# A change to a kernel

A Trainium2 kernel in raw Bass. Each change is traced through the code before it is run; then its result is given, and at the end why.

## The inputs

From the reference program:

~~~python
kernel_name = 'mk_gnn_resnorm_d1_gnn_r8_8cd8c2'
_drawn_inputs = setup_inputs
def setup_inputs(seed: int=0):
    np.random.seed(seed)
    _w = jnp.asarray
    def _rec_inputs():
        import jax
        import jax.numpy as jnp
        _gk = jax.random.key(seed)
        x = -0.000202 + 1 * jax.random.normal(jax.random.fold_in(_gk, 1), (6250, 128), jnp.float32)
        _s = jax.random.randint(jax.random.fold_in(_gk, 2), (100000,), 0, 6250, jnp.int32)
        _d = jax.random.randint(jax.random.fold_in(_gk, 3), (100000,), 0, 6250, jnp.int32)
        _loop = jnp.arange(6250, dtype=jnp.int32)
        src = jnp.concatenate([_s, _d, _loop])
        dst = jnp.concatenate([_d, _s, _loop])
        _o = jnp.argsort(dst, stable=True)
        src = src[_o]
        dst = dst[_o]
        edge_attr_128 = -6.47781e-05 + 0.999943 * jax.random.normal(jax.random.fold_in(_gk, 11), (206250, 128), jnp.float32)
        return (x, src, dst, edge_attr_128)
    x, src, dst, edge_attr_128 = _rec_inputs()
    def _L0_gnn_setup():
        import jax, jax.numpy as jnp
        import numpy as np
        N_NODES = 6250
        N_EDGES = 200000
        F = 128
        UNITS = 128
        def leaky_relu2(x):
            return jnp.where(x > 0, x, 0.2 * x)
        def glorot(key, shape):
            lim = np.sqrt(6.0 / (shape[0] + shape[1]))
            return jax.random.uniform(key, shape, jnp.float32, -lim, lim)
        key = jax.random.key(seed)
        ks = jax.random.split(key, 8)
        node = jax.random.normal(ks[0], (N_NODES, F), jnp.float32)
        edge = jax.random.normal(ks[1], (N_EDGES, F), jnp.float32)
        edge_index = jax.random.randint(ks[2], (N_EDGES, 2), 0, N_NODES, jnp.int64)
        W_lin = glorot(ks[3], (F, UNITS))
        b_lin = jnp.zeros((UNITS,), jnp.float32)
        W_att = glorot(ks[4], (2 * F, UNITS))
        b_att = jnp.zeros((UNITS,), jnp.float32)
        w_alpha = glorot(ks[5], (UNITS, 1))
        return {'node': node, 'edge': edge, 'edge_index': edge_index, 'W_lin': W_lin, 'b_lin': b_lin, 'W_att': W_att, 'b_att': b_att, 'w_alpha': w_alpha}
    _L0_gnn_all = _L0_gnn_setup()
    _L0_gnn_in = {k: v for k, v in _L0_gnn_all.items() if k in ('W_lin', 'b_lin', 'W_att', 'b_att', 'w_alpha')}
    del _L0_gnn_all
    return {'x': x, 'src': src, 'dst': dst, 'edge_attr_128': edge_attr_128, 'L0_gnn_W_lin': _L0_gnn_in['W_lin'], 'L0_gnn_b_lin': _L0_gnn_in['b_lin'], 'L0_gnn_W_att': _L0_gnn_in['W_att'], 'L0_gnn_b_att': _L0_gnn_in['b_att'], 'L0_gnn_w_alpha': _L0_gnn_in['w_alpha']}
def setup_inputs(seed=0):
    import zlib
    import numpy as np
    out = dict(_drawn_inputs(seed))
    spreads = {'L0_gnn_b_lin': (0.0, 0.1), 'L0_gnn_b_att': (0.0, 0.8)}
    factors = {}
    for name, (base, spread) in spreads.items():
        noise = np.random.default_rng([zlib.crc32(name.encode()), seed]).standard_normal(out[name].shape)
        drawn = base * np.exp(spread * noise) if base else spread * noise
        out[name] = jnp.asarray(drawn.astype(out[name].dtype))
    for name, factor in factors.items():
        out[name] = (out[name] * factor).astype(out[name].dtype)
    return out
~~~

## The kernel

This version passes the check below. Parts that the changes do not touch are left out, as marked.

~~~python
from contextlib import ExitStack
import concourse.bass as bass
from concourse import mybir
F32 = mybir.dt.float32
BF16 = mybir.dt.bfloat16
I32 = mybir.dt.int32
ALU = mybir.AluOpType
ACT = mybir.ActivationFunctionType
AX_X = mybir.AxisListType.X
P = 128
BIG = float(2.0 ** 100)
LOW = float(2.0 ** 90)
EPS = 1e-5
SLOPE = 0.2
def gnn_kernel(nc, x, src, dst, w_lin, b_lin, w_att, b_att, w_alpha, out):
    N, F = x.shape
# ... lines 17 to 19 left out
    C = 4
    CHUNK = C * P
    PER = 4
    UNIT = P
    U = 8
    R = 2 * F + 1
    ONES = 2 * F
    W = 512
    PIECE = W // 2
    LOCAL = W.bit_length() - 1
    PHASES = LOCAL + P.bit_length() - 1
    RUNS = 2 * (PHASES - LOCAL)
    UNIT_BITS = UNIT.bit_length() - 1
# ... lines 33 to 36 left out
    SENDER_BITS = 13
    BLOCK_BITS = SENDER_BITS + UNIT_BITS
    MARK = 1 << 30
    OPEN = 3
    SETS = OPEN + 1
# ... lines 42 to 44 left out
    NO = KEPT // PER
    LEFT_ROWS = LEFT * UNIT // W
    FULL_ROWS = P - LEFT_ROWS
    FROM = [0] + [W * P + n * FULL_ROWS * W for n in range(OPEN)]
    E_L = E - FROM[OPEN]
    ROWS_L, REST_L = E_L // W, E_L % W
# ... lines 51 to 53 left out
    NCHS = [NO] * OPEN + [NL]
    BEGIN = [NO * s for s in range(SETS)]
    NCH = sum(NCHS)
# ... lines 57 to 62 left out
    def stages_of(run):
        stages = LOCAL if run % 2 == 0 else (run + 1) // 2
        if run == RUNS - 1:
# ... lines 66 to 68 left out
    for run in range(RUNS):
# ... lines 70 to 73 left out
    PAD_AT, SORTED = ends_in[0], ends_in[-1]
# ... lines 75 to 79 left out
    def run_ends_of(s):
        step = PREPARING + LOCAL * (LOCAL - 1) // 4 + (COUNTING + PADDING if s == OPEN else 0)
        ends = []
        for run in range(RUNS):
# ... lines 84 to 92 left out
    turn_at = {SORT_FROM[s] + run_ends[s][run] + 1: (s, run) for s in range(1, SETS) for run in range(RUNS - 1)}
# ... lines 94 to 110 left out
    entry_at = {BEGIN[s] + 2: s for s in range(OPEN)}
    absent_at = {BEGIN[s] + 4: s for s in range(OPEN)}
    carry_at = {BEGIN[s] + 6: s for s in range(OPEN)}
    GROUPS = PER
    GROUP = KEPT // GROUPS
    boundary_at = {BEGIN[s + 1] - 3: s for s in range(OPEN)}
    group_at = {BEGIN[s] + NO // GROUPS * (g + 1) + 1: (s, g) for s in range(OPEN) for g in range(GROUPS - 1)}
    X_LESS_AT = 100
    assert all(at + U + 2 < BEGIN[s] for at, s in senders_at.items())
    assert all(at < BEGIN[s + 1] - 4 for at, s in group_at.items() for s in [s[0]])
    aside_no = {}
    for name in (("rows", 0), ("before", 0), ("cols", 0)):
        aside_no[name] = len(aside_no) + 1
    for k in range(NCH):
        for kind, at in (("turn", turn_at), ("rows", rows_at), ("before", before_at), ("cols", cols_at),
                         ("totals", {TOTALS_AT: OPEN}), ("absent", absent_at), ("group", group_at)):
            if k in at:
                aside_no[(kind, at[k])] = len(aside_no) + 1
        if k in boundary_at:
            for kind in ("group", "lows", "old"):
                s = boundary_at[k]
# ... lines 132 to 139 stand in the diff
    sorted_dram = [nc.dram_tensor(f"windows{s}", [WINDOWS, UNIT], F32, kind="Internal").ap() for s in range(OPEN)]
    lanes_dram = [nc.dram_tensor(f"lane_list{s}", [P * W], BF16, kind="Internal").ap() for s in range(SETS)]
    with ExitStack() as ctx:
        def sb(name, shape, dt):
            return ctx.enter_context(nc.sbuf_tensor(name, shape, dt))
        def psum(name, shape, dt):
            return ctx.enter_context(nc.psum_tensor(name, shape, dt))
        def sem(name):
            return ctx.enter_context(nc.semaphore(name))
        identf = sb("identf", [P, P], F32)
        identb = sb("identb", [P, P], BF16)
        minusb = sb("minusb", [P, P], BF16)
        onesb = sb("onesb", [P, P], BF16)
        other = sb("other", [P, P], BF16)
        earlier = sb("earlier", [P, P], F32)
        part_f = sb("part_f", [P, 1], F32)
        onesf = sb("onesf", [P, P], F32)
        part_i = sb("part_i", [P, 1], I32)
        bit_i = sb("bit_i", [P, 1], I32)
# ... lines 159 to 168 left out
        sums = sb("sums", [P, NB, F + 1], F32)
        keys_i = sb("keys", [P, 2, W], I32)
        keys = keys_i[:].bitcast(F32)
        rows_of = sb("rows_of", [P, W], F32)
        kept = sb("kept", [P, W], F32)
        columns = sb("columns", [P, W], F32)
        bits = sb("bits", [P, W], I32)
        lane_rows = sb("lane_rows", [P, W], BF16)
        senders = sb("senders", [P, 2, W], I32)
        blocks = sb("blocks", [P, KEPT], I32)
        limits = sb("limits", [P, 2, PER], F32)
        limit_blocks = sb("limit_blocks", [P, 2, PER], I32)
# ... lines 181 to 184 left out
        before = sb("before", [P, 1], F32)
        unmoved = sb("unmoved", [P, PER], F32)
        place_i = sb("place_i", [P, PER], I32)
        window_i = sb("window_i", [P, PER], I32)
        window_no = sb("window_no", [P, PER], F32)
        window_up = sb("window_up", [P, PER], F32)
        firsts = sb("firsts", [P, 2, GROUPS], I32)
        first_blocks = sb("first_blocks", [P, 2, GROUPS], I32)
# ... lines 193 to 198 left out
        lows_T = sb("lows_T", [NB, P], F32)
# ... lines 200 to 203 left out
        left = sb("left", [P, EACH_LEFT], I32)
# ... lines 205 to 209 left out
        block_i = sb("block_i", [P, NB + 1], I32)
# ... lines 211 to 214 left out
        nb_i = sb("nb_i", [P, NB], I32)
# ... lines 216 to 218 left out
        pad_i = sb("pad_i", [P, PC], I32)
        pad_row_bit = sb("pad_row_bit", [P, PC], I32)
        pad_col = sb("pad_col", [P, PC], I32)
        pad_marks = sb("pad_marks", [P, PC], I32)
        pad_up = sb("pad_up", [P, PC], F32)
        pad_turn = sb("pad_turn", [P, PC], F32)
        pad_sign = sb("pad_sign", [P, PC], F32)
        pad_block = sb("pad_block", [P, 2, PC], F32)
        pad_keys = sb("pad_keys", [P, PC], I32)
        pad_out = sb("pad_out", [P, PC], F32)
        packed = sb("packed", [1, NCH], I32)
        lanes_all = sb("lanes_all", [P, LANE_RING, CHUNK], BF16)
# ... lines 231 to 237 stand in the diff
        sloped = sb("sloped", [P, 2, CHUNK], F32)
        growth = sb("growth", [P, 4, PER], F32)
        shrink = sb("shrink", [P, 4, PER], F32)
        spare = sb("spare", [P, 4 * CHUNK], F32)
        recip = sb("recip", [P, NB], F32)
        offset = sb("offset", [P, NB], F32)
        weightsT = spare[:, 0:2 * CHUNK].rearrange("p (s e) -> p s e", s=2)
        weights = spare[:, 2 * CHUNK:4 * CHUNK].rearrange("p (s e) -> p s e", s=2)
        stats = spare[:, 0:6 * NB].rearrange("p (b s) -> p b s", s=6)
        moments = spare[:, 6 * NB:8 * NB].rearrange("p (b s) -> p b s", s=2)
        early = rows[:].rearrange("p u c r -> p (u c r)")
        qv_out = early[:, 0:4 * R].rearrange("p (s n r) -> p s n r", s=2, r=R)
        xT = early[:, 4 * R:4 * R + 8 * P].rearrange("p (s c) -> p s c", s=2)
        elu_work = early[:, 0:NB * F].rearrange("p (b f) -> p b f", f=F)
        turned_ps = psum("turned_ps", [P, 4 * CHUNK], F32)
        aside = turned_ps[:, 0:CHUNK]
        weights_ps = turned_ps[:, CHUNK:2 * CHUNK]
# ... lines 255 to 258 left out
        rows_i = rows_of[:].bitcast(I32)
        kept_i = kept[:].bitcast(I32)
        columns_i = columns[:].bitcast(I32)
        senders_of = senders[:].rearrange("q s (c n) -> q s n c", n=P)
        fresh_at = fresh[:].rearrange("p (u t) -> p u t", t=2)
        new_peaks_at = peaks[:, 2:].rearrange("p (u t) -> p u t", t=2)
        lows_at = lows[:].rearrange("p (u t) -> p u t", t=2)
# ... lines 266 to 288 left out
        turned = sem("turned")
        turn_out = sem("turn_out")
        aside_ps = sem("aside_ps")
        aside_out = sem("aside_out")
        windowed = sem("windowed")
# ... lines 294 to 301 left out
        unpacked = sem("unpacked")
        blocks_ready = sem("blocks_ready")
        cleared = sem("cleared")
        blk_packed = sem("blk_packed")
        fresh_ready = sem("fresh_ready")
        unit_block_ready = sem("unit_block_ready")
        entered = sem("entered")
        lasts_ready = sem("lasts_ready")
        carry_ready = sem("carry_ready")
        xT_ps = sem("xT_ps")
        xT_ready = sem("xT_ready")
        pqv_ps = sem("pqv_ps")
        part_ready = sem("part_ready")
        p_less = sem("p_less")
        qv_ready = sem("qv_ready")
        qv_stored = [sem("qv_stored0"), sem("qv_stored1")]
# ... lines 318 to 324 stand in the diff
        sloped_ready = sem("sloped_ready")
        leaky_ready = sem("leaky_ready")
        masked_done = sem("masked_done")
        unit_low_ready = sem("unit_low_ready")
        new_low_ready = sem("new_low_ready")
        growth_ready = sem("growth_ready")
        weightsT_ready = sem("weightsT_ready")
        weights_done = sem("weights_done")
        weights_ready = sem("weights_ready")
        shrink_ready = sem("shrink_ready")
        low_sums_done = sem("low_sums_done")
        high_sums_done = sem("high_sums_done")
        sums_ready = sem("sums_ready")
# ... lines 338 to 357 left out
        def blocks_of(engine, k, times=1):
# ... lines 359 to 367 left out
        def place(k):
            s = min(k // NO, OPEN)
            return s, k - BEGIN[s]
        block = ctx.enter_context(nc.Block())
        @block.sync
        def _(sp):
            def load_edges(s):
                whole = FULL_ROWS if 0 < s < OPEN else P if s == 0 else ROWS_L
                for side, a in enumerate((src, dst)):
                    sp.dma_start(keys_i[0:whole, side, :],
                                 a[FROM[s]:FROM[s] + whole * W].rearrange("(p c) -> p c", c=W)).then_inc(edges_in[s], 16)
                    if s == OPEN:
                        sp.dma_start(keys_i[ROWS_L:ROWS_L + 1, side, 0:REST_L],
# ... lines 381 to 393 left out
            def read_kept(s):
                sp.wait_ge(scattered, 64 * (s + 1))
                sp.dma_start(kept[0:NO, :], sorted_dram[s][0:KEPT, :].rearrange("(n c) e -> n (c e)", c=PER)).then_inc(kept_in[s], 16)
                sp.dma_start(firsts[0:GROUP, 0, :].bitcast(F32),
                             sorted_dram[s][0:KEPT, 0:1].rearrange("(g m) e -> m (g e)", m=GROUP), allow_slow_non_contiguous=True).then_inc(firsts_in[s], 16)
                following = sorted_dram[s][1:KEPT + 1, 0:1].rearrange("(g m) e -> m (g e)", m=GROUP)
                sp.dma_start(firsts[0:GROUP - 1, 1, :].bitcast(F32), following[0:GROUP - 1, :],
                             allow_slow_non_contiguous=True).then_inc(firsts_in[s], 16)
                sp.dma_start(firsts[GROUP - 1:GROUP, 1, 0:GROUPS - 1].bitcast(F32),
# ... lines 403 to 407 left out
            sp.wait_ge(cleared, 5)
            sp.wait_ge(aside_ps, aside_no["rows", 0])
# ... lines 410 to 412 left out
            def lanes_of(k):
                s, n = place(k)
# ... lines 415 to 421 left out
            def besides(k):
# ... lines 423 to 427 left out
                if k in edges_at:
                    s = edges_at[k]
                    sp.wait_ge(aside_ps, aside_no["rows", s - 1])
# ... lines 431 to 435 left out
                if k in left_at:
                    s = left_at[k]
                    sp.wait_ge(prepared[s], 2)
                    sp.dma_start(keys[LEFT_AT[s]:LEFT_AT[s] + LEFT_ROWS, 0, :],
# ... lines 440 to 448 left out
                if k == PADS_AT + 7:
                    sp.wait_ge(pads_stored, 16)
                    sp.dma_start(keys[PADS_FROM:PADS_FROM + PROWS, PAD_AT, :],
                                 pads_dram[:].rearrange("p c -> (p c)").rearrange("(q w) -> q w", w=W)).then_inc(pads_in, 16)
            for k in range(NCH):
# ... lines 454 to 465 left out
            sp.wait_ge(qv_stored[1], 16 * (PAIRS // 2))
            sp.wait_ge(stored, 16 * (len(BATCHES) + 2))
        @block.gpsimd
        def _(pool):
            g = nc.gpsimd
            g.iota(block_i[:], pattern=[[1, NB + 1]], base=0, channel_multiplier=0).then_inc(consts, 1)
            g.iota(part_i[:], pattern=[[0, 1]], base=0, channel_multiplier=1).then_inc(consts, 1)
            g.iota(pad_i[:], pattern=[[1, PC]], base=0, channel_multiplier=PC).then_inc(consts, 1)
            g.iota(window_i[:], pattern=[[1, PER]], base=0, channel_multiplier=PER).then_inc(consts, 1)
            pool.wait_ge(filled, 7)
            for t, one in ((identf, 1.0), (identb, 1.0), (minusb, -1.0), (other, 0.0)):
                g.affine_select(out=t[:], in_=t[:], compare_op=ALU.not_equal, fill=one, base=0,
# ... lines 478 to 483 stand in the diff
            pool.wait_ge(bias_split, 1)
            for at in (low, high):
                g.tensor_tensor(bias_f[at, :], bias_f[at, :], bias_parts[at, :], ALU.subtract).then_inc(bias_split, 1)
            pool.wait_ge(bias_split, 3)
            for at in (low, high):
                g.tensor_copy(bias_parts[at, :], bias_f[at, :]).then_inc(bias_split, 1)
            pool.wait_ge(bias_split, 5)
            g.tensor_tensor(bias_f[high, :], bias_f[high, :], bias_parts[high, :], ALU.subtract).then_inc(bias_split, 1)
# ... lines 492 to 502 stand in the diff
                pool.nop(nofuse=True)
                for c in range(PER):
                    g.indirect_dma_start(
                        out=sorted_dram[s], out_offset=bass.IndirectOffsetOnAxis(ap=place_i[:, c:c + 1], axis=0),
                        in_=rows_of[:, c * UNIT:(c + 1) * UNIT], in_offset=None,
                    ).then_inc(scattered, 16)
            scatter(0)
            pool.wait_ge(qv_stored[0], 16 * (PAIRS - PAIRS // 2))
# ... lines 511 to 524 stand in the diff
                    scatter(scatter_at[k])
                gather(k)
        @block.scalar
        def _(act):
            a = nc.scalar
            act.wait_ge(filled, 1)
            for part in (0, 32, 64):
                a.dma_start(bias_f[part:part + 1, 0:F], b_att.rearrange("(a d) -> a d", a=1)).then_inc(weights_in, 16)
                a.dma_start(bias_f[part:part + 1, 2 * F:3 * F], b_lin.rearrange("(a d) -> a d", a=1)).then_inc(weights_in, 16)
            a.dma_start(w_row[:], w_alpha.rearrange("d a -> a d").to_broadcast([P, F])).then_inc(weights_in, 16)
            a.dma_start(w_col[:], w_alpha).then_inc(weights_in, 16)
            a.dma_start(w3[:, 0:F], w_att[0:F, :]).then_inc(weights_in, 16)
            a.dma_start(w3[:, F:2 * F], w_att[F:2 * F, :]).then_inc(weights_in, 16)
            a.dma_start(w3[:, 2 * F:3 * F], w_lin).then_inc(weights_in, 16)
            def copy_xT(q):
# ... lines 540 to 543 left out
                a.activation(xT[:, q % 2, 0:n], masked_ps[:, q % 2, 0:n], ACT.Copy).then_inc(xT_ready, 1)
            def copy_part(g, part):
                n = min(2, NB - 2 * g)
                a.activation(p_parts[part][:, 2 * g * F:(2 * g + n) * F].rearrange("p (n f) -> p n f", f=F),
                             pair_ps[g % 2][:, 0:n, 0:F], ACT.Copy).then_inc(part_ready, 1)
            def table_pair(g):
# ... lines 550 to 554 left out
                a.activation(qv_out[:, g % 2, 0:n, 0:ONES], pair_ps[g % 2][:, 0:n, F:3 * F], ACT.Copy).then_inc(qv_ready, 1)
# ... lines 556 to 562 left out
            for g in TABLE_BEFORE:
# ... lines 564 to 572 left out
                same, other_way = (slice(0, 1), slice(1, 2)) if last else (slice(0, 4, 3), slice(1, 3))
                a.activation(outs[:, :, same, :], ins[:, :, same, :], ACT.Identity)
                return a.activation(outs[:, :, other_way, :], ins[:, :, other_way, :], ACT.Identity, scale=-1.0)
            for run in range(RUNS - 1):
                for h in (0, 1):
                    act.wait_ge(turned, 2 * run + h + 1)
                    at = slice(h * PIECE, (h + 1) * PIECE)
                    piece_out(run, turned_ps[:, h * CHUNK:h * CHUNK + PIECE], keys[:, 1 - ends_in[run], at]).then_inc(turn_out, 1)
                for g in TABLE_BEHIND.get(run, []):
                    table_pair(g)
            def aside_copy(name, out, ps, **more):
                act.wait_ge(aside_ps, aside_no[name])
                a.activation(out, ps, ACT.Copy, **more).then_inc(aside_out, 1)
            def rows_out(s):
                if s:
                    act.wait_ge(scattered, 64 * min(s, OPEN))
                aside_copy(("rows", s), rows_of[:], aside)
            def before_out(s):
                aside_copy(("before", s), before[:], aside[:, 0:1])
            def columns_out(s):
                aside_copy(("cols", s), columns[:].rearrange("p (c n) -> p c n", n=P)[:, :, 0:NO],
                           aside.rearrange("p (c n) -> p c n", n=P)[:, :, 0:NO])
            rows_out(0)
# ... lines 596 to 609 stand in the diff
                    act.wait_ge(leaky_ready, k - 1)
                a.activation(sloped[:, k % 2, :], hidden_ps[:, k % 2, :], ACT.Copy, scale=SLOPE).then_inc(sloped_ready, 1)
            def weigh(k):
                if k >= 2:
                    act.wait_ge(weights_done, k - 1)
                act.wait_ge(new_low_ready, k + 1)
                at = place(k)[1] * 2 * PER + 2
                for n in range(PER):
                    unit = slice(n * UNIT, (n + 1) * UNIT)
                    last = a.activation(weightsT[:, k % 2, unit], masked_ps[:, k % 2, unit], ACT.Exp,
                                        bias=peaks[:, at + 2 * n:at + 2 * n + 1])
                last.then_inc(weightsT_ready, 1)
            def lessen(k):
                act.wait_ge(growth_ready, k + 1)
                if k >= 4:
                    act.wait_ge(sums_ready, (k - 3) * PER)
                a.activation(shrink[:, k % 4, :], growth[:, k % 4, :], ACT.Exp, scale=-1.0).then_inc(shrink_ready, 1)
            def copy_weights(k):
                act.wait_ge(weights_done, k + 1)
# ... lines 629 to 636 stand in the diff
                slope(k)
# ... lines 638 to 644 stand in the diff
                if k + 4 < NCH:
                    slope(k + 4)
                if k + 1 < NCH:
# ... lines 648 to 655 stand in the diff
                    s, run = turn_at[k]
                    act.wait_ge(aside_ps, aside_no["turn", (s, run)])
                    piece_out(run, aside, keys[:, 1 - ends_in[run], :]).then_inc(aside_out, 1)
                if k in rows_at:
                    rows_out(rows_at[k])
                if k in before_at:
                    before_out(before_at[k])
                if k in cols_at:
                    columns_out(cols_at[k])
                if k == TOTALS_AT:
                    aside_copy(("totals", OPEN), sign_sums[:], aside[:, 0:NB + 1])
                if k in absent_at:
                    aside_copy(("absent", absent_at[k]), absent[:], aside[0:NB, 0:1], scale=-1.0, bias=1.0)
                if k in group_at:
                    group_out(*group_at[k])
                if k in boundary_at:
                    s = boundary_at[k]
                    group_out(s, GROUPS - 1)
                    aside_copy(("lows", s), lows_T[:], aside[0:NB, 0:P])
                    aside_copy(("old", s), lows_at[:, 0:NCHS[s + 1] * PER, 0], aside[:, 0:NCHS[s + 1] * PER])
# ... lines 676 to 682 left out
                if 0 <= b < NB:
                    at = slice(b, min(b + X_STEP, NB))
                    a.activation(x_sb[:, at, :], x_sb[:, at, :], ACT.Copy, bias=-1.0).then_inc(x_less, 1)
            def group_out(s, g):
                aside_copy(("group", (s, g)), peaks_T[0:GROUP, g, :], aside[0:GROUP, 0:P])
            for k in range(NCH):
                step(k)
            for g in range(SLICES):
                at = slice(g * BY, (g + 1) * BY)
                act.wait_ge(divided, g + 1)
                a.activation(elu_work[:, at, :], sums[:, at, 0:F], ACT.Exp).then_inc(exp_done, 1)
# ... lines 694 to 702 left out
        def _(pe):
# ... lines 704 to 709 left out
            def turn_x(q):
                if q >= 2:
                    pe.wait_ge(xT_ready, q - 1)
                for n in range(min(4, NB - 4 * q)):
                    mm = t.transpose(masked_ps[:, q % 2, n * P:(n + 1) * P], x_sb[:, 4 * q + n, :], identf[:])
                mm.then_inc(xT_ps, 1)
            def project(g):
# ... lines 717 to 720 left out
                for n in range(min(2, NB - 2 * g)):
                    whole = pair_ps[g % 2][:, n, 0:3 * F]
                    at = (2 * g + n) % 4 * P
                    t.matmul(whole, xT[:, g // 2 % 2, at:at + P], w3[:], start=True, stop=False, skip_group_check=True)
                    mm = t.matmul(whole, onesb[:], bias_parts[:], start=False, stop=False, skip_group_check=True)
                mm.then_inc(pqv_ps, 1)
            def lessen_p(g, part):
# ... lines 728 to 730 left out
                for n in range(min(2, NB - 2 * g)):
                    at = (2 * g + n) * F
                    mm = t.matmul(pair_ps[g % 2][:, n, 0:F], minusb[:], p_parts[part][:, at:at + F], start=False,
                                  stop=(part == 1), skip_group_check=True)
                mm.then_inc(p_less, 1)
# ... lines 736 to 744 left out
            for g in TABLE_BEFORE:
                table_pair(g)
            for run in range(RUNS - 1):
                for h in (0, 1):
# ... lines 749 to 751 left out
                    for at in range(0, PIECE, P):
                        mm = t.transpose(turned_ps[:, h * CHUNK + at:h * CHUNK + at + P],
                                         keys[:, ends_in[run], h * PIECE + at:h * PIECE + at + P], identf[:])
                    mm.then_inc(turned, 1)
                for g in TABLE_BEHIND.get(run, []):
                    table_pair(g)
            def aside_free(name):
                pe.wait_ge(aside_out, aside_no[name] - 1)
            def turn_rows(s):
                if s == 0:
                    pe.wait_ge(turn_out, 2 * (RUNS - 1))
                pe.wait_ge(run_done[s], 2 * RUNS + 1 if s == 0 else RUNS)
                aside_free(("rows", s))
                for c in range(C):
                    mm = t.transpose(aside[:, c * P:(c + 1) * P], keys[:, SORTED, c * P:(c + 1) * P], identf[:])
                mm.then_inc(aside_ps, 1)
            def count_before(s):
                pe.wait_ge(windowed, 8 * s + 5)
                aside_free(("before", s))
                t.matmul(aside[:, 0:1], earlier[:], mixed_sum[:, PER - 1:PER], start=True, stop=True).then_inc(aside_ps, 1)
            def turn_kept(s):
                pe.wait_ge(kept_in[s], 16)
                aside_free(("cols", s))
                for c in range(C):
                    mm = t.transpose(aside[:, c * P:c * P + NO], kept[0:NO, c * P:(c + 1) * P], identf[0:NO, 0:NO])
                mm.then_inc(aside_ps, 1)
            turn_rows(0)
            count_before(0)
            for g in TABLE_LAST:
                table_pair(g)
            turn_kept(0)
            def hidden(k, of):
# ... lines 784 to 786 left out
                pe.wait_ge(gathered[k % U], (k // U + 1) * (16 * C))
                whole = hidden_ps[:, k % 2, :]
                for c in range(C):
                    unit = slice(c * P, (c + 1) * P)
                    t.matmul(whole[:, unit], rows[:, k % U, c, 0:F], identf[:], is_transpose=True,
                             start=True, stop=False, skip_group_check=True)
                    for s in range(3):
                        mm = t.matmul(whole[:, unit], p_parts[s][:, bass.ds(of[c], F)],
                                      onehotT[:, k % 4, unit], start=False, stop=(s == 2), skip_group_check=True)
                mm.then_inc(hidden_done, 1)
            def mask(k):
# ... lines 798 to 800 left out
                whole = masked_ps[:, k % 2, :]
                t.matmul(whole, other[:], onehotT[:, k % 4, :], start=True, stop=False)
                t.matmul(whole, w_cols[:], leaky[:, k % 2, :], start=False, stop=True).then_inc(masked_done, 1)
            def turn_weights(k):
# ... lines 805 to 807 left out
                for c in range(C):
                    mm = t.transpose(weights_ps[:, c * P:(c + 1) * P], weightsT[:, k % 2, c * P:(c + 1) * P], identf[:])
                mm.then_inc(weights_done, 1)
            def unit_sums(k, first, end, done):
# ... lines 812 to 814 left out
                for c in range(first, end):
                    mm = t.matmul(unit_sums_ps[:, c, :], weights[:, k % 2, c * P:(c + 1) * P],
                                  rows[:, k % U, c, F:R], start=True, stop=True)
                mm.then_inc(done, 1)
            def low_sums(k):
                unit_sums(k, 0, PER // 2, low_sums_done)
            def high_sums(k):
                unit_sums(k, PER // 2, PER, high_sums_done)
# ... lines 823 to 834 left out
            def step(k):
                if k + 4 < NCH:
                    s, n = place(k + 4)
# ... lines 838 to 841 left out
                if k + 4 < NCH:
                    hidden(k + 4, of)
                if k + 1 < NCH:
                    turn_weights(k + 1)
                if k + 3 < NCH:
                    mask(k + 3)
                if k + 1 < NCH:
                    low_sums(k + 1)
                besides(k)
            def besides(k):
                if k in turn_at:
# ... lines 853 to 857 left out
                    for c in range(C):
                        mm = t.transpose(aside[:, c * P:(c + 1) * P], keys[:, ends_in[run], c * P:(c + 1) * P], identf[:])
                    mm.then_inc(aside_ps, 1)
# ... lines 861 to 866 left out
                if k == TOTALS_AT:
                    pe.wait_ge(counted, 2 + 2 * 5 + 1)
                    aside_free(("totals", OPEN))
                    t.matmul(aside[:, 0:NB + 1], onesf[:], all_signs[:], start=True, stop=True).then_inc(aside_ps, 1)
                if k in absent_at:
# ... lines 872 to 874 left out
                    for g in range(GROUPS):
                        mm = t.matmul(aside[0:NB, 0:1], last_of[0:GROUP, g, :], onesf[0:GROUP, 0:1],
                                      start=(g == 0), stop=(g == GROUPS - 1))
                    mm.then_inc(aside_ps, 1)
                if k in group_at:
                    turn_peaks(*group_at[k])
                if k in boundary_at:
# ... lines 882 to 884 left out
                    aside_free(("lows", s))
                    for g in range(GROUPS):
                        t.matmul(aside[0:NB, 0:P], last_of[0:GROUP, g, :], peaks_T[0:GROUP, g, :], start=(g == 0), stop=False)
                    t.matmul(aside[0:NB, 0:P], carry[:], lows_T[:], start=False, stop=True).then_inc(aside_ps, 1)
# ... lines 889 to 891 left out
                    t.matmul(aside[:, 0:units], lows_T[:], unit_block[:, 0:units], start=True, stop=True).then_inc(aside_ps, 1)
            def turn_peaks(s, g):
                pe.wait_ge(new_low_ready, BEGIN[s] + NO // GROUPS * (g + 1))
                aside_free(("group", (s, g)))
                t.transpose(aside[0:GROUP, 0:P], new_peaks_at[:, g * GROUP:(g + 1) * GROUP, 0], identf[:]).then_inc(aside_ps, 1)
            for k in range(NCH):
                step(k)
        @block.vector
        def _(dve):
# ... lines 901 to 903 left out
            v.memset(identf[:], 0.0).then_inc(filled, 1)
            v.memset(identb[:], 0.0).then_inc(filled, 1)
            v.memset(minusb[:], 0.0).then_inc(filled, 1)
            v.memset(other[:], -BIG).then_inc(filled, 1)
# ... lines 908 to 912 left out
            v.memset(peaks[:, 0:1], 0.5 * BIG).then_inc(filled, 1)
# ... lines 914 to 938 left out
            v.tensor_scalar(pad_row_bit[:], pad_col[:], P - 1, MARK | PAD_ROW, ALU.bitwise_and,
# ... lines 940 to 942 left out
            def pack_keys(s, packing):
                first, second = keys_i[packing, 0, :], keys_i[packing, 1, :]
                v.tensor_scalar(first, first, SENDER_BITS, MARK, ALU.logical_shift_left, ALU.bitwise_or).then_inc(prepared[s], 1)
                dve.wait_ge(prepared[s], 1)
                v.tensor_tensor(first, first, second, ALU.bitwise_or).then_inc(prepared[s], 1)
            def sign_rows(s):
                dve.wait_ge(prepared[s], 2)
                v.tensor_scalar(keys[:, 0, :], keys[:, 0, :], row_sign[:], None, ALU.mult).then_inc(prepared[s], 1)
# ... lines 951 to 954 left out
                dve.wait_ge(pad_rows_ready, 1)
                v.tensor_scalar(pad_rows[:, 0:F], pad_rows[:, 0:F], LOW, None, ALU.add).then_inc(pad_rows_ready, 2)
                v.tensor_scalar(w_cols[:], onesf[:], w_col[:], None, ALU.mult).then_inc(w_cols_ready, 1)
            def compare(src, dst, dist):
                ins, outs = [x.rearrange("p (m t d) -> p m t d", t=2, d=dist) for x in (src, dst)]
                a, b = ins[:, :, 0, :], ins[:, :, 1, :]
                v.tensor_tensor(outs[:, :, 0, :], a, b, ALU.min)
                return v.tensor_tensor(outs[:, :, 1, :], a, b, ALU.max)
            def compare_mirrored(src, dst, half):
                ins, outs = [x.rearrange("p (m t d) -> p m t d", t=2, d=half) for x in (src, dst)]
                a, b = ins[:, :, 0, :], ins[:, :, 1, ::-1]
                v.tensor_tensor(outs[:, :, 0, :], a, b, ALU.min)
# ... lines 967 to 974 stand in the diff
                v.tensor_scalar(limit_blocks[:], limits[:].bitcast(I32), BLOCK_BITS, None, ALU.arith_shift_right).then_inc(windowed, 1)
                dve.wait_ge(windowed, n + 3)
                v.tensor_tensor(mixed_up[:], limit_blocks[:, 0, :], limit_blocks[:, 1, :], ALU.not_equal).then_inc(windowed, 1)
                dve.wait_ge(windowed, n + 4)
                v.tensor_tensor_scan(mixed_sum[:], mixed_up[:], mixed_up[:], 0.0, ALU.add, ALU.max).then_inc(windowed, 1)
                dve.wait_ge(windowed, n + 5)
                v.tensor_tensor(mixed_before[:], mixed_sum[:], mixed_up[:], ALU.subtract).then_inc(windowed, 1)
                v.tensor_tensor(unmoved[:], mixed_up[:], window_up[:], ALU.mult).then_inc(windowed, 1)
            def find_places(s):
                dve.wait_ge(aside_out, aside_no["before", s])
                dve.wait_ge(windowed, 8 * s + 7)
                v.scalar_tensor_tensor(out=mixed_place[:], in0=mixed_before[:], scalar=before[:], in1=window_no[:],
# ... lines 987 to 991 left out
            def find_lanes(s):
# ... lines 993 to 995 left out
                    dve.wait_ge(kept_in[s], 16)
                    v.tensor_scalar(bits[0:NO, :], kept_i[0:NO, :], SENDER_BITS, P - 1, ALU.arith_shift_right,
                                    ALU.bitwise_and).then_inc(lanes_made, 1)
                    dve.wait_ge(lanes_made, s + 1)
                    v.tensor_copy(lane_rows[0:NO, :], bits[0:NO, :]).then_inc(lanes_ready, 1)
                else:
                    dve.wait_ge(aside_out, aside_no["rows", s])
                    v.tensor_scalar(kept_i[:], rows_i[:], (1 << SENDER_BITS) - 1, None, ALU.bitwise_and).then_inc(lanes_made, 1)
                    v.tensor_scalar(bits[:], rows_i[:], SENDER_BITS, P - 1, ALU.arith_shift_right,
                                    ALU.bitwise_and).then_inc(lanes_made, 1)
                    dve.wait_ge(lanes_made, s + 1)
                    v.tensor_scalar(lane_rows[:], kept_i[:], float(PAD_ROW), float(P), ALU.is_ge, ALU.mult).then_inc(lanes_made, 1)
# ... lines 1008 to 1022 stand in the diff
                units = NCHS[s] * PER
                v.tensor_scalar(blocks[:, 0:units].rearrange("p (n c) -> p n c", c=PER), columns_of(s), BLOCK_BITS, 63,
                                ALU.arith_shift_right, ALU.bitwise_and).then_inc(blocks_ready, 1)
                dve.wait_ge(blocks_ready, s + 1)
                if s == OPEN:
                    v.tensor_scalar(blocks[:, 0:units], blocks[:, 0:units], float(NB - 1), None, ALU.min).then_inc(blocks_ready, 1)
                    dve.wait_ge(blocks_ready, s + 2)
                four = blocks[0:1, 0:units].rearrange("a (w n) -> a n w", n=4)
                words = packed[:, BEGIN[s]:BEGIN[s] + NCHS[s]]
                v.tensor_copy(words, four[:, 3, :]).then_inc(blk_packed, 1)
                for n in (2, 1, 0):
                    dve.wait_ge(blk_packed, 4 * s + 3 - n)
                    v.scalar_tensor_tensor(out=words, in0=words, scalar=8, in1=four[:, n, :],
                                           op0=ALU.logical_shift_left, op1=ALU.bitwise_or).then_inc(blk_packed, 1)
                dve.wait_ge(cleared, 1)
                first = BEGIN[s] * PER
                later = fresh_at[:, first + 1:first + units, 0]
                v.memset(fresh_at[:, first:first + 1, 0], 0.5 * BIG).then_inc(fresh_ready, 1)
                v.tensor_tensor(later, blocks[:, 1:units], blocks[:, 0:units - 1], ALU.not_equal).then_inc(fresh_ready, 1)
                dve.wait_ge(fresh_ready, 3 * s + 2)
                v.tensor_scalar(later, later, 1.5 * BIG, -BIG, ALU.mult, ALU.add).then_inc(fresh_ready, 1)
# ... lines 1044 to 1046 left out
            def find_lasts(s):
                dve.wait_ge(cleared, 5)
                dve.wait_ge(firsts_in[s], 48)
                v.tensor_scalar(first_blocks[0:GROUP], firsts[0:GROUP], BLOCK_BITS, 63, ALU.arith_shift_right,
# ... lines 1051 to 1056 left out
                if s:
                    dve.wait_ge(aside_out, aside_no["old", s - 1])
# ... lines 1059 to 1062 left out
            def find_carry(s):
                dve.wait_ge(aside_out, aside_no["absent", s])
                v.tensor_scalar(carry[:], identf[0:NB, 0:NB], absent[:], None, ALU.mult).then_inc(carry_ready, 1)
            def empty_last():
                dve.wait_ge(aside_ps, aside_no["rows", OPEN - 1])
                v.memset(keys_i[:, 0, :], PAD_ROW + P - 1).then_inc(emptied, 1)
                v.memset(keys_i[:, 1, :], PAD_ROW).then_inc(emptied, 1)
# ... lines 1070 to 1078 left out
            def count_left():
                dve.wait_ge(counts_in, 16)
                v.tensor_scalar(left[:], left[:], BLOCK_BITS, 63, ALU.arith_shift_right, ALU.bitwise_and).then_inc(counted, 1)
# ... lines 1082 to 1097 left out
            def padding():
                dve.wait_ge(aside_out, aside_no["totals", OPEN])
# ... lines 1100 to 1126 left out
                v.scalar_tensor_tensor(out=pad_keys[:], in0=pad_keys[:], scalar=BLOCK_BITS,
# ... lines 1128 to 1131 left out
            def sort_in_loop(s):
# ... lines 1133 to 1140 left out
                if s == OPEN:
                    v.tensor_copy(keys[64:P, 1, :], keys[64:P, 0, :]).then_inc(prepared[s], 1)
# ... lines 1143 to 1148 left out
                for n, (phase, stage) in enumerate(stages):
# ... lines 1150 to 1152 left out
                    step_of(keys[sorting, now, :], keys[sorting, 1 - now, :], 1 << stage).then_inc(compared[s], 1)
# ... lines 1154 to 1158 left out
                for run in range(RUNS):
                    if run:
# ... lines 1161 to 1163 left out
                        dve.wait_ge(aside_out, aside_no["turn", (s, run - 1)])
                        sorting = slice(0, P)
                    stages, phase = stages_of(run), phase_of(run)
                    for n in range(stages):
                        dve.wait_ge(compared[s], done)
                        src, dst = keys[sorting, now, :], keys[sorting, 1 - now, :]
                        if run == 0 and n == 0:
                            last = compare_mirrored(src, dst, PIECE)
                        elif run % 2 == 0:
                            last = compare(src, dst, W >> (n + 1))
                        elif n >= phase - LOCAL:
# ... lines 1175 to 1192 left out
            for phase in range(1, LOCAL):
                for stage in reversed(range(phase)):
# ... lines 1195 to 1197 left out
                    step_of(keys[:, now, :], keys[:, 1 - now, :], 1 << stage).then_inc(compared[0], 1)
                    done, now = done + 1, 1 - now
            def within(now, done, mirrored=False):
                small = LOCAL - 1
                dve.wait_ge(compared[0], done)
                (compare_mirrored if mirrored else compare)(keys[:, now, :], keys[:, 1 - now, :], PIECE).then_inc(compared[0], 1)
                now, done = 1 - now, done + 1
                left_to = [done, done]
                for n in range(small + LEAD):
                    for h, stage in ((0, n), (1, n - LEAD)):
                        if 0 <= stage < small:
# ... lines 1209 to 1212 left out
                            compare(keys[:, side, at], keys[:, 1 - side, at], PIECE >> (stage + 1)).then_inc(
# ... lines 1214 to 1219 left out
            for run in range(1, RUNS):
# ... lines 1221 to 1223 left out
                if run % 2:
                    stages = phase - LOCAL
                    for h in (0, 1):
                        side = [keys[:, n, h * PIECE:(h + 1) * PIECE] for n in (now, 1 - now)]
# ... lines 1228 to 1236 left out
                    if run == RUNS - 1:
                        dve.wait_ge(run_done[0], 2 * RUNS)
                        now = (now + stages) % 2
                        for stage in range(LOCAL - 1, UNIT_BITS - 1, -1):
# ... lines 1241 to 1243 left out
                            compare(keys[:, now, :], keys[:, 1 - now, :], 1 << stage).then_inc(
# ... lines 1245 to 1249 left out
            assert now == SORTED
# ... lines 1251 to 1257 left out
            dve.wait_ge(cleared, 3)
# ... lines 1259 to 1269 left out
            def lowest(k):
                dve.wait_ge(masked_done, k + 1)
                n = place(k)[1]
                v.tensor_reduce(lows_at[:, n * PER:(n + 1) * PER, 1], masked_ps[:, k % 2, :].rearrange("p (i e) -> p i e", i=PER), AX_X,
                                ALU.max, negate=True).then_inc(unit_low_ready, 1)
            def new_peaks(k):
                s, n = place(k)
                if n == 0:
                    dve.wait_ge(fresh_ready, 3 * (s + 1))
                    if s:
                        dve.wait_ge(aside_out, aside_no["old", s - 1])
# ... lines 1281 to 1285 left out
                v.tensor_tensor_scan(peaks[:, at + 1:at + 1 + 2 * PER], fresh[:, k * (2 * PER):(k + 1) * (2 * PER)],
                                     lows[:, at:at + 2 * PER], first, ALU.max, ALU.min).then_inc(new_low_ready, 1)
            def grow(k):
# ... lines 1289 to 1291 left out
                at = place(k)[1] * 2 * PER + 1
                pairs = peaks[:, at:at + 2 * PER].rearrange("p (u t) -> p u t", t=2)
                v.tensor_tensor(growth[:, k % 4, :], pairs[:, :, 0], pairs[:, :, 1], ALU.subtract).then_inc(growth_ready, 1)
            def add_sums(k, i, of):
# ... lines 1296 to 1298 left out
                if i == PER // 2:
                    dve.wait_ge(high_sums_done, k + 1)
                if k >= 1 or i:
                    dve.wait_ge(sums_ready, k * PER + i)
                at = sums[:, bass.ds(of[i], 1), :].rearrange("p a f -> p (a f)")
# ... lines 1304 to 1343 left out
            def step(k):
                if k + 2 < NCH:
                    lowest(k + 2)
                s, n = place(k)
# ... lines 1348 to 1351 left out
                if k + 2 < NCH:
                    new_peaks(k + 2)
                add_sums(k, 1, of)
                if k + 3 < NCH:
# ... lines 1356 to 1358 left out
                if k + 2 < NCH:
                    grow(k + 2)
                if k + 5 < NCH:
                    make_onehot(k + 5)
                add_sums(k, 3, of)
            for k in range(NCH):
                step(k)
            dve.wait_ge(sums_ready, NCH * PER)
            v.tensor_scalar(recip[:], sums[:, :, F], 1e-12, None, ALU.max).then_inc(finish, 1)
# ... lines 1368 to 1370 left out
            for g in range(SLICES):
                at = slice(g * BY, (g + 1) * BY)
                n = sums[:, at, 0:F]
                v.tensor_tensor(n, n, recip[:, at].unsqueeze(2).to_broadcast([P, BY, F]), ALU.mult).then_inc(divided, 1)
            dve.wait_ge(x_less, -(-NB // X_STEP))
            for n, (first, end) in enumerate(BATCHES):
                for g in range(first, end):
# ... lines 1378 to 1383 left out
                    v.scalar_tensor_tensor(out=y, in0=sums[:, at, 0:F], scalar=0.0, in1=y,
# ... lines 1385 to 1421 left out
~~~

## The check

Each version is built for the chip and then run in the instruction-level simulator with its race detector on. The run must end, and the outputs must be finite and agree with the reference within bounds. A version can fail by a data race, a semaphore race, a deadlock, NaN or inf, wrong values, a read of memory that it has not written, or a refusal by the build. The simulator fills memory that was never written with NaN and refuses most reads of bytes that still belong to an earlier tile.

## Change 1, to the kernel above

~~~diff
--- before.py
+++ after.py
@@ -132,8 +132,8 @@
                 aside_no[(kind, (s, GROUPS - 1) if kind == "group" else s)] = len(aside_no) + 1
     QUADS = -(-NB // 4)
     PAIRS = -(-NB // 2)
-    TABLE_BEFORE = [0, 1, 2, 3, 4, 5, 6, 7]
-    TABLE_BEHIND = {1: [8, 9], 3: [10, 11], 5: [12, 13], 6: [14], 7: [15, 16], 8: [17], 9: [18, 19], 10: [20], 11: [21, 22], 12: [23]}
+    TABLE_BEFORE = [0, 1, 2, 3, 4, 5, 6]
+    TABLE_BEHIND = {1: [7, 8], 3: [9, 10], 5: [11, 12], 6: [13], 7: [14, 15], 8: [16], 9: [17, 18], 10: [19], 11: [20, 21], 12: [22, 23]}
     TABLE_LAST = [24]
     table = nc.dram_tensor("qv_table", [(NB + 1) * P, R], F32, kind="Internal").ap()
     pads_dram = nc.dram_tensor("pads", [P, PC], F32, kind="Internal").ap()
@@ -231,7 +231,6 @@
         fresh = sb("fresh", [P, NCH * 2 * PER], BF16)
         peaks = sb("peaks", [P, 2 + 2 * KEPT], F32)
         lows = sb("lows", [P, 2 * KEPT], F32)
-        index = sb("index", [P, U, C], I32)
         rows = sb("rows", [P, U, C, R], F32)
         onehotT = sb("onehotT", [P, 4, CHUNK], BF16)
         leaky = sb("leaky", [P, 2, CHUNK], F32)
@@ -318,7 +317,6 @@
         pad_rows_ready = sem("pad_rows_ready")
         pad_rows_stored = sem("pad_rows_stored")
         w_cols_ready = sem("w_cols_ready")
-        indexed = sem("indexed")
         gathered = [sem(f"gathered{r}") for r in range(U)]
         onehotT_ready = sem("onehotT_ready")
         hidden_done = sem("hidden_done")
@@ -478,6 +476,11 @@
                                 pattern=[[-1, P]], channel_multiplier=1).then_inc(consts, 1)
             g.affine_select(out=earlier[:], in_=earlier[:], compare_op=ALU.is_gt, fill=0.0, base=0,
                             pattern=[[1, P]], channel_multiplier=-1).then_inc(consts, 1)
+            g.memset(fresh[:], -BIG).then_inc(cleared, 1)
+            g.memset(sums[:], 0.0).then_inc(cleared, 1)
+            g.memset(lows[:], BIG).then_inc(cleared, 1)
+            g.memset(lows_T[:], BIG).then_inc(cleared, 1)
+            g.memset(firsts[:], MARK | 63 << BLOCK_BITS).then_inc(cleared, 1)
             pool.wait_ge(weights_in, 11 * 16)
             low, high = slice(32, 64), slice(64, 96)
             g.tensor_copy(bias_parts[:], bias_f[:]).then_inc(bias_split, 1)
@@ -492,11 +495,6 @@
             pool.wait_ge(bias_split, 6)
             g.tensor_copy(bias_parts[high, :], bias_f[high, :]).then_inc(bias_split, 1)
             pool.wait_ge(bias_split, 7)
-            g.memset(fresh[:], -BIG).then_inc(cleared, 1)
-            g.memset(sums[:], 0.0).then_inc(cleared, 1)
-            g.memset(lows[:], BIG).then_inc(cleared, 1)
-            g.memset(lows_T[:], BIG).then_inc(cleared, 1)
-            g.memset(firsts[:], MARK | 63 << BLOCK_BITS).then_inc(cleared, 1)
             def scatter(s):
                 pool.wait_ge(aside_out, aside_no["rows", s])
                 pool.wait_ge(placed, s + 1)
@@ -511,14 +509,16 @@
             pool.wait_ge(qv_stored[1], 16 * (PAIRS // 2))
             pool.wait_ge(pad_rows_stored, 16)
             def gather(k):
-                pool.wait_ge(indexed, k + 1)
+                s, n = place(k)
+                if n == 0:
+                    pool.wait_ge(unpacked, s + 1)
                 if k >= U:
                     pool.wait_ge(high_sums_done, k - U + 1)
                 pool.nop(nofuse=True)
                 for c in range(C):
                     g.indirect_dma_start(
                         out=rows[:, k % U, c, :], out_offset=None, in_=table,
-                        in_offset=bass.IndirectOffsetOnAxis(ap=index[:, k % U, c:c + 1], axis=0),
+                        in_offset=bass.IndirectOffsetOnAxis(ap=senders[:, s % 2, c * P + n:c * P + n + 1], axis=0),
                     ).then_inc(gathered[k % U], 16)
             for k in range(NCH):
                 if k in scatter_at:
@@ -596,14 +596,9 @@
             before_out(0)
             for g in TABLE_LAST:
                 table_pair(g)
-            columns_out(0)
-            def stage_index(k):
-                s, n = place(k)
-                if k >= U:
-                    act.wait_ge(gathered[k % U], k // U * (16 * C))
-                if n == 0:
-                    act.wait_ge(unpacked, s + 1)
-                a.activation(index[:, k % U, :], senders_of[:, s % 2, n, :], ACT.Copy).then_inc(indexed, 1)
+            act.wait_ge(unpacked, 1)
+            act.wait_ge(blocks_ready, 1)
+            act.sem_inc(aside_out, 1)
             def slope(k):
                 act.wait_ge(hidden_done, k + 1)
                 if k >= 2:
@@ -629,8 +624,6 @@
                 if k >= 2:
                     act.wait_ge(high_sums_done, k - 1)
                 a.activation(weights[:, k % 2, :], weights_ps, ACT.Copy).then_inc(weights_ready, 1)
-            for k in range(U):
-                stage_index(k)
             for k in range(4):
                 if k >= 2:
                     weigh(k - 2)
@@ -638,7 +631,6 @@
                 if k >= 2:
                     lessen(k - 2)
             copy_weights(0)
-            stage_index(U)
             def step(k):
                 if k + 2 < NCH:
                     weigh(k + 2)
@@ -648,8 +640,6 @@
                     copy_weights(k + 1)
                 if k + 2 < NCH:
                     lessen(k + 2)
-                if k + U + 1 < NCH:
-                    stage_index(k + U + 1)
                 besides(k)
             def besides(k):
                 if k in turn_at:
@@ -967,8 +957,8 @@
                 return v.tensor_tensor(outs[:, :, 1, :], a, b, ALU.max)
             def find_windows(s):
                 n = 8 * s
-                dve.wait_ge(aside_out, aside_no["rows", s])
-                windows = rows_of[:].rearrange("p (c e) -> p c e", c=PER)
+                dve.wait_ge(aside_ps if s == 0 else aside_out, aside_no["rows", s])
+                windows = (aside if s == 0 else rows_of[:]).rearrange("p (c e) -> p c e", c=PER)
                 v.tensor_reduce(limits[:, 0, :], windows, AX_X, ALU.max).then_inc(windowed, 1)
                 v.tensor_reduce(limits[:, 1, :], windows, AX_X, ALU.min).then_inc(windowed, 1)
                 dve.wait_ge(windowed, n + 2)
@@ -1008,15 +998,17 @@
                     dve.wait_ge(lanes_made, s + 3)
                     v.tensor_tensor(lane_rows[:], lane_rows[:], bits[:], ALU.add).then_inc(lanes_ready, 1)
             def columns_of(s):
-                whole = columns_i if s < OPEN else keys_i[:, SORTED, :]
+                whole = aside.bitcast(I32) if s == 0 else columns_i if s < OPEN else keys_i[:, SORTED, :]
                 return whole.rearrange("p (c n) -> p n c", n=P)[:, 0:NCHS[s], :]
             def find_senders(s):
-                if s < OPEN:
+                if s == 0:
+                    dve.wait_ge(aside_ps, aside_no["cols", s])
+                elif s < OPEN:
                     dve.wait_ge(aside_out, aside_no["cols", s])
                 else:
                     dve.wait_ge(run_done[s], RUNS)
                 if s >= 2:
-                    dve.wait_ge(indexed, BEGIN[s - 1])
+                    dve.wait_ge(high_sums_done, BEGIN[s - 1])
                 v.tensor_scalar(senders_of[:, s % 2, 0:NCHS[s], :], columns_of(s), (1 << SENDER_BITS) - 1, None,
                                 ALU.bitwise_and).then_inc(unpacked, 1)
             def find_blocks(s):
~~~

### Trace

1. The hunks in order.
- H1: the table pairs are regrouped; pair 7 moves behind run 1, and run 12 takes 22 and 23. Touches `pair_ps`, `xT`, `qv_out` and `table`.
- H2, H3: the tensor `index` and the semaphore `indexed` go.
- H4, H5: five GpSimd memsets (`fresh`, `sums`, `lows`, `lows_T`, `firsts`, semaphore `cleared`) move ahead of the bias split.
- H6: `gather` waits on `unpacked` at n == 0 and takes its offsets straight from `senders`.
- H7: `columns_out(0)` and `stage_index` go; ScalarE waits on `unpacked`, `blocks_ready`, then `sem_inc(aside_out, 1)`.
- H8 to H10: calls of `stage_index` go.
- H11: `find_windows(0)` waits on `aside_ps` and reduces from `aside` (PSUM) in place of `rows_of`.
- H12: `columns_of(0)` is `aside.bitcast(I32)`; `find_senders(0)` waits on `aside_ps`; for s >= 2 the wait is on `high_sums_done`.

2. Numbers. `aside_no` starts as rows 0 = 1, before 0 = 2, cols 0 = 3. `turned_ps` is [P, 4 * CHUNK] fp32, 2048 columns, 8 KiB, four banks of 512 columns. `aside = turned_ps[:, 0:CHUNK]` is columns 0 to 511, 2 KiB, all 128 partitions: one bank, all four quadrants. W = 512, so `rows_of[:]` has the same [128, 512] shape.

3. H11, writer of `aside`. `turn_rows(0)` waits `turn_out >= 2 * (RUNS - 1)`, `run_done[0]` and `aside_out >= 0`, issues four transposes into `aside`, and ends with `mm.then_inc(aside_ps, 1)`. `aside_ps` becomes 1. VectorE's new wait is `aside_ps >= aside_no["rows", 0]` = 1, so its two reduces read finished data. Shape: `aside` as (c e) with c = 4 gives four windows of 128, as before. An fp32 read of PSUM with a single PSUM input is legal on VectorE. Write before read holds.

4. H11, the other reader. Does anything keep ScalarE off that bank while VectorE reads it? `rows_out(0)` is unchanged: `if s:` is skipped, and `aside_copy(("rows", 0), rows_of[:], aside)` runs `act.wait_ge(aside_ps, aside_no[name])`, value 1, then `a.activation(out, ps, ACT.Copy)` over all of `aside`. The copy is still needed, since `scatter(0)` reads `rows_of`.
Before the change VectorE waited on `aside_out >= 1`, raised by that copy, and read SBUF. Now both engines are released by the same increment, `aside_ps` 0 to 1. ScalarE reads 512 columns; VectorE reads the same 512 columns twice (max, then min).
In `find_windows` the only wait ahead of the reduces is the `aside_ps` one. In `rows_out(0)` there is no wait on `windowed`. Neither read is ordered after the other by a printed line.
The Trainium skill, page "PSUM — Partial Sum Buffer", states that two engines on one bank and quadrant at the same time raise `PSUM_COLLISION`, that a ScalarE read against a VectorE read counts, and that colliding readers mostly get wrong data. Both accesses being reads gives no cover. The lines around the call of `find_windows(0)` (1251 to 1269) are left out. The printed `dve.wait_ge(cleared, 3)` there concerns GpSimd only. On the printed lines this is an unordered ScalarE and VectorE pair on the bank of `aside`.

5. H11, the next overwrite. `count_before(0)` writes `aside[:, 0:1]` after `windowed >= 5` and `aside_out >= 1`. The reduces give `windowed` 1 and 2, and the shift waits `n + 2` before giving 3, so 5 implies both reduces are complete. `aside_out >= 1` covers the ScalarE copy. TensorE is ordered after both readers.

6. H12 and H7, set 0 columns. `turn_kept(0)` waits `aside_out >= 2` (raised by `before_out(0)`), writes `aside[:, c*P : c*P + NO]` and raises `aside_ps` to 3. `find_senders(0)` waits for 3. `columns_of(0)` reads "p (c n) -> p n c" with n in 0:NO, the columns just written. ScalarE no longer reads `aside` here, so VectorE is the sole reader; an int32 view is a 4-byte read. `find_blocks(0)` also reads `columns_of(0)` and raises `blocks_ready` to 1. ScalarE waits `unpacked >= 1` and `blocks_ready >= 1`, each attached to a reading instruction, then takes `aside_out` from 2 to 3.
Could that sequencer increment pass the one from `before_out(0)`? `unpacked >= 1` needs `aside_ps` 3, which needs `aside_out >= 2`, so it comes later. The count stays at 3 for cols 0, and the next `aside_free` releases TensorE only after both VectorE reads.

7. First writer of `columns`. With `columns_out(0)` gone, `columns_i` is read only for 0 < s < OPEN, after `aside_out >= aside_no["cols", s]`, which `columns_out(s)` raises. No unwritten read appears in the printed lines.

8. H6, indices. `senders_of` is "q s (c n) -> q s n c" with n = 128, so element (n, c) lies at column c * 128 + n, which is the new offset `c * P + n`. For k = 0: columns 0, 128, 256, 384 of side 0. For k = BEGIN[1]: s = 1, n = 0, wait `unpacked >= 2`, side 1. For the last k: s = 3, side 1, n = NL - 1, inside `0:NCHS[3]`. The operand is an int32 [128, 1] slice in SBUF, as `index` was.

9. Waits lost with `stage_index`. The wait on `gathered` guarded `index`, which is gone. The `unpacked` wait moved to `gather`. `indexed >= BEGIN[s - 1]` guarded the rewrite of `senders[:, s % 2]`. For s = 2 the new wait is `high_sums_done >= BEGIN[1]`: chunks 0 to NO - 1 are summed, each after `hidden(k)` waited on the full `gathered` count, so the gathers of set 0 have finished with their offsets. Deadlock: the wait is later than before, but `assert all(at + U + 2 < BEGIN[s] ...)` bounds `senders_at` only from above; its definition is left out, so no cycle is shown. The aliasing of `rows` with `early` is still covered by the `qv_stored` waits ahead of `gather`.

10. H4, H5. The memsets keep their order and their values 1 to 5 of `cleared`; the five tensors are separate allocations, and neither the `affine_select` before nor the `tensor_copy(bias_parts...)` after touches them.

11. H1. The pairs still run 0 to 24 once each in rising order, and TensorE and ScalarE walk the same lists. RUNS = 2 * (16 - 9) = 14, so run goes 0 to 12 and key 12 is reached. The waits inside `table_pair` are left out.

12. Weighing. Steps 5 to 11 close, or rest on lines that are not printed. Step 4 stays open: the reduces of `find_windows(0)` and the copy of `rows_out(0)` start from one increment and read one PSUM bank with no order between them on any schedule. It is met right after the first sort, before any gather. The forecast is a failure by a PSUM bank conflict on `aside`, a data race.

Verdict before the run: it fails with a data race (chance of passing: 22 in 100).

### Result

The version failed with a data race.

~~~text
PsumBankConflict: PSUM bank conflict (core 0): Activation READ(turned_ps) and the earlier DVE READ(turned_ps) both use PSUM bank 0, partitions 0-31, and nothing orders them: the earlier instruction is DVE instruction #465 and engine Activation is only synchronized with DVE instructions through #463.
Prior Instruction I-51929 : DVE TensorReduce out=[dt.float32@limits_set+4:[[8, 128], [1, 4]]] in=[dt.float32@turned_ps_set:[[2048, 128], [128, 4], [1, 128]]] op=AluOpType.min axis=AxisListType.X  update:S[windowed]++1
Current Instruction I-7203 : ACT Activation wait:S[aside_ps]>=1 out=[dt.float32@rows_of_set:[[512, 128], [1, 512]]] in=[dt.float32@turned_ps_set:[[2048, 128], [1, 512]], 0, 1, 0] func=ActivationFunctionType.Copy  update:S[aside_out]++1
~~~

## Trying a fix

Step 4 found this fault. DVE instruction #465 is the ALU.min reduce of `find_windows(0)`, the second to raise `windowed`; the Activation waiting on `aside_ps` >= 1 is the copy in `rows_out(0)`. A repair can hold that copy until `windowed` is 2, which keeps the early PSUM reduces.

~~~diff
--- before.py
+++ after.py
@@ -587,4 +587,6 @@
                 if s:
                     act.wait_ge(scattered, 64 * min(s, OPEN))
+                else:
+                    act.wait_ge(windowed, 2)
                 aside_copy(("rows", s), rows_of[:], aside)
             def before_out(s):
~~~

At set 0 the first two increments of `windowed` belong to the two reduces; the third waits for both, so the count is exact. The reduces need only `aside_ps` >= 1 and no copy, so no printed cycle appears. TensorE already waits for both readers before it overwrites `aside`. The remaining risk is a second fault behind this one, in the direct column reads, the bare `sem_inc` or the regrouped table pairs, whose waits are partly left out. Chance of passing: 84 in 100.

The patched version passed the check.

The run confirms that the added wait orders the pair, and shows no second fault in the simulator; the patched version was not run on a chip. The patch cures the fault: ScalarE now copies after both reduces. It gives up the overlap of that copy with the reduces, while the reduces still read PSUM directly. The regrouped pairs and moved memsets passed only together with the rest, so no run tested them alone.

## Why change 1 failed

The deciding rule is in the Trainium skill, page "PSUM — Partial Sum Buffer": two engines on one bank and quadrant at once collide, read against read included. In the passing kernel VectorE waited on `aside_out`, which the copy raised, and read `rows_of` in SBUF, so the copy stood alone on the bank.

By that page a chip is harmed too when the reads overlap: status 1004 and mostly wrong data for the readers (not run).

The trace in hindsight. The forecast was right. Step 4 decided it, and it holds. It left open whether the unprinted lines around the call of `find_windows(0)` order the two reads; the message settles that nothing does. Steps 9 and 11 rested partly on left-out lines (`senders_at`, the waits in `table_pair`). The patched version leaves those lines as they are and passes, so the check found no second fault in them; on a chip this is not run.

To carry over. When a change moves a VectorE read from an SBUF copy to the PSUM source, check whether the ScalarE copy of that bank remains and whether anything orders it against the new read; here one TensorE increment released both. Two readers on different engines that share a bank and quadrant need an order between them, or else separate banks or quadrants.
